# A change to a kernel

A Trainium2 kernel in raw Bass. Each change is traced through the code before it is run; then its result is given, and at the end why.

## The inputs

From the reference program:

~~~python
kernel_name = 'mk_decoder_preln_d4_seqx_r8_9e159d'
~~~

The reference program's inputs, by name, type and shape:

~~~text
x: float32 [8, 256, 128]
ctx_1024: float32 [8, 64, 128]
mask_1xSxS2_if1: int32 [1, 256, 64]
L0_attn_Wq: float32 [128, 128]
L0_attn_Wk: float32 [128, 128]
L0_attn_Wv: float32 [128, 128]
L0_attn_Wo: float32 [128, 128]
L0_attn_norm_w: float32 [16]
L0_xattn_Wq: float32 [128, 128]
L0_xattn_bq: float32 [128]
L0_xattn_Wk: float32 [128, 128]
L0_xattn_bk: float32 [128]
L0_xattn_Wv: float32 [128, 128]
L0_xattn_bv: float32 [128]
L0_xattn_Wo: float32 [128, 128]
L0_xattn_bo: float32 [128]
L0_ffn_weight: float32 [128, 128]
L0_ffn_bias: float32 [128]
L1_attn_W_kv: float32 [128, 32]
L1_attn_g_kv: float32 [32]
L1_attn_W_kdec: float32 [32, 128]
L1_attn_W_vdec: float32 [32, 128]
L1_attn_W_q: float32 [128, 64]
L1_attn_W_qdec: float32 [64, 128]
L1_attn_W_krope: float32 [128, 512]
L1_attn_W_qrope: float32 [64, 512]
L1_attn_W_o: float32 [128, 128]
L1_ffn_centroids: float32 [16, 128]
L1_ffn_expert_biases: float32 [16]
L1_ffn_Wr: float32 [16, 128, 128]
L1_ffn_br: float32 [16, 128]
L1_ffn_Ws: float32 [2, 128, 128]
L1_ffn_bs: float32 [2, 128]
L2_attn_q_proj_weight: float32 [128, 128]
L2_attn_k_proj_weight: float32 [128, 128]
L2_attn_v_proj_weight: float32 [128, 128]
L2_attn_o_proj_weight: float32 [128, 128]
L2_xattn_Wq: float32 [128, 128]
L2_xattn_bq: float32 [128]
L2_xattn_Wk: float32 [128, 128]
L2_xattn_bk: float32 [128]
L2_xattn_Wv: float32 [128, 128]
L2_xattn_bv: float32 [128]
L2_xattn_Wo: float32 [128, 128]
L2_xattn_bo: float32 [128]
L2_ffn_router_w: float32 [64, 128]
L2_ffn_e_bias: float32 [64]
L2_ffn_gate_w: float32 [64, 128, 64]
L2_ffn_up_w: float32 [64, 128, 64]
L2_ffn_down_w: float32 [64, 64, 128]
L2_ffn_sh_gate_w: float32 [128, 256]
L2_ffn_sh_up_w: float32 [128, 256]
L2_ffn_sh_down_w: float32 [256, 128]
L3_attn_wq: float32 [128, 128]
L3_attn_wk: float32 [128, 128]
L3_attn_wv: float32 [128, 128]
L3_attn_wo: float32 [128, 128]
L3_attn_norm1_w: float32 [128]
L3_attn_norm2_w: float32 [128]
L3_attn_w1: float32 [512, 128]
L3_attn_w2: float32 [128, 512]
L3_attn_w3: float32 [512, 128]
L3_xattn_Wq: float32 [128, 128]
L3_xattn_bq: float32 [128]
L3_xattn_Aq: float32 [16, 128]
L3_xattn_Bq: float32 [128, 16]
L3_xattn_Wf: float32 [256, 128]
L3_xattn_bf: float32 [256]
L3_xattn_Af: float32 [16, 128]
L3_xattn_Bf: float32 [256, 16]
L3_xattn_Wp: float32 [128, 128]
L3_xattn_bp: float32 [128]
L3_xattn_Ap: float32 [16, 128]
L3_xattn_Bp: float32 [128, 16]
L3_ffn_Wr: float32 [8, 128]
L3_ffn_W1: float32 [8, 512, 128]
L3_ffn_b1: float32 [8, 512]
L3_ffn_W2: float32 [8, 128, 512]
L3_ffn_b2: float32 [8, 128]
~~~

## The kernel

This version passes the check below. Parts that the changes do not touch are left out, as marked.

~~~python
from contextlib import ExitStack, contextmanager
import numpy as np
import concourse.bass as bass
from concourse import mybir
F32 = mybir.dt.float32
F32R = mybir.dt.float32r
BF16 = mybir.dt.bfloat16
I32 = mybir.dt.int32
ALU = mybir.AluOpType
ACT = mybir.ActivationFunctionType
X = mybir.AxisListType.X
ds = bass.ds
P = 128
B = 8
S = 256
T = S // P
TILES = B * T
C = 64
# ... lines 19 to 22 left out
        self.eng, self.sem, self.turn, self.per_turn, self.n = eng, sem, turn, per_turn, 0
# ... lines 24 to 34 left out
        def sem(what):
            sems.append(own.enter_context(nc.semaphore(f"{name}_{what}")))
            return sems[-1]
        def sb(what, shape, dtype=F32):
            return own.enter_context(nc.sbuf_tensor(f"{name}_{what}", shape, dtype))
# ... lines 40 to 89 left out
def linear_attention(nc, net):
    H, D, G = 8, 16, 2
    J = H // G
# ... lines 93 to 95 left out
    with layer(nc, "l0a") as (sem, sb):
# ... lines 97 to 101 left out
        v1 = sb("v1", [P, T, H, 32])
# ... lines 103 to 110 left out
        cleared = sem("cleared")
        vec, squares_ready, rms_ready = sem("vec"), sem("squares_ready"), sem("rms_ready")
        hT_psum, qkv_psum, s_psum = sem("hT_psum"), sem("qkv_psum"), sem("s_psum")
        o_psum, oTT_psum, onT_psum, y_psum = sem("o_psum"), sem("oTT_psum"), sem("onT_psum"), sem("y_psum")
# ... lines 115 to 119 left out
        v_ps = ps[:, 0, 0:T * P]
# ... lines 121 to 123 left out
        o_ps = ps[:, 6, :]
# ... lines 125 to 127 left out
        with nc.Block() as block:
            @block.gpsimd
            def _(pool):
                pool.memset(qT[:], 0.0).then_inc(cleared, 1)
                pool.memset(v1[:], 0.0).then_inc(cleared, 1)
                pool.wait_ge(cleared, 2)
                pool.memset(v1[:, :, :, D:D + 1], 1.0).then_inc(cleared, 1)
            @block.tensor
            def _(pe):
                pe.wait_ge(net.loaded["L0_attn"], 16)
                pe.wait_ge(net.loaded["consts"], 16)
                with pe.Fori(0, B) as b:
# ... lines 140 to 148 left out
                    for t in range(T):
                        last = pe.matmul(v_ps[:, t * P:(t + 1) * P], hT[:, t * P:(t + 1) * P], w["Wv"], start=True, stop=True)
# ... lines 151 to 160 left out
                    for g in range(G):
                        for k in range(T):
                            for j in range(J):
                                hd = g * J + j
                                if k == 0:
                                    out, rhs = o_ps[32 * j:32 * j + 32, g * S:(g + 1) * S], sT[:, hd, 0:S]
                                else:
                                    out, rhs = o_ps[32 * j:32 * j + 32, g * S + P:(g + 1) * S], sT[:, hd, S:S + P]
                                last = pe.matmul(out, v1[:, k, hd, :], rhs, start=(k == 0), stop=(k == T - 1))
                    last.then_inc(o_psum, 1)
# ... lines 171 to 185 left out
            def _(act):
                act.wait_ge(cleared, 3)
                with act.Fori(0, B) as b:
                    act.wait_ge(hT_psum, b + 1)
                    act.copy(hT[:], hT_ps).then_inc(hT_ready, 1)
                    act.wait_ge(qkv_psum, b + 1)
                    for j in range(J):
                        rows = slice(32 * j, 32 * j + 32)
                        act.copy(qT[rows, :, j, :], q_ps[rows, :].rearrange("p (g s) -> p g s", g=G)).then_inc(q_ready, 1)
                    act.wait_ge(s_psum, 3 * b + 3)
                    act.copy(sT[:, :, P:S], bank_pair(s_bank[2])).then_inc(s_full, 1)
                    act.wait_ge(o_psum, b + 1)
                    act.copy(oT[:], o_ps).then_inc(oT_ready, 1)
# ... lines 199 to 201 left out
                    act.copy(onT[:], onT_ps).then_inc(onT_ready, 1)
            @block.vector
            def _(dve):
# ... lines 205 to 207 left out
                dve.wait_ge(cleared, 3)
                norm_scales(dve, net, norm_step)
                dve.wait_ge(norm_step, NORM_STEPS)
                with dve.Fori(0, B) as b:
# ... lines 212 to 215 left out
                    dve.tensor_copy(v1[:, :, :, 0:D], v_ps.rearrange("p (t h d) -> p t h d", t=T, h=H)).then_inc(kv_ready, 1)
# ... lines 217 to 242 left out
H16, D8 = 16, 8
PAIRS = H16 // 2
SLOT = P // 2
def in_turn(eng, steps):
    def turn(b, behind=True, ahead=True):
        for lead, step in steps:
            if (lead < 0 and not behind) or (lead > 0 and not ahead):
                continue
            step(b + lead)
    for lead, step in steps:
        if lead > 0:
            step(0)
    turn(0, behind=False)
    with eng.Fori(1, B - 1) as b:
        turn(b)
    turn(B - 1, ahead=False)
    for lead, step in steps:
        if lead < 0:
            step(B - 1)
def is_first(b):
    return isinstance(b, int) and b == 0
def split_maxima(dve, b, nmax, nrest, mparts, m_step, m_ready):
    dve.tensor_copy(mparts[:, :, 0:H16], nmax[:]).then_inc(m_ready, 1)
    dve.wait_ge(m_ready, 3 * b + 1)
    dve.tensor_tensor(nrest[:], nmax[:], mparts[:, :, 0:H16], ALU.subtract).then_inc(m_step, 1)
    dve.wait_ge(m_step, b + 1)
    dve.tensor_copy(mparts[:, :, H16:2 * H16], nrest[:]).then_inc(m_ready, 1)
    dve.wait_ge(m_ready, 3 * b + 2)
    dve.tensor_tensor(mparts[:, :, 2 * H16:3 * H16], nrest[:], mparts[:, :, H16:2 * H16], ALU.subtract).then_inc(m_ready, 1)
class SplitProjections:
    dtype = BF16
    expands = 0
    scale = D8 ** -0.5
    K_PARTS, Q_PARTS = ((0, 0, 3), (1, 3, 6), (2, 6, 8)), ((0, 0, 8), (1, 1, 8), (2, 2, 6))
    def __init__(self, net, name, sem, sb, ps):
        self.net, self.w = net, net.weights[name]
        self.name = name
        self.rope = "cos" in self.w
        self.h = sb("h", [P, T, P])
        self.hT = sb("hT", [P, S])
        self.hT_ps = ps[:, 6, 0:S]
        self.v_ps = ps[:, 6, S:S + T * P]
        self.qk_ps = ps[:, 7, :]
        self.qk = sb("qk", [P, 2, T, P])
        self.rot = sb("rot", [P, 2, T, P]) if self.rope else None
        self.rest = sb("rest", [P, 2 * T * P])
        self.part = sb("part", [P, 3, 2, T * P], BF16)
        self.tok = sb("tok", [P, 2, T * H16, SLOT], BF16)
        self.h_ready, self.hT_psum, self.hT_ready = sem("h_ready"), sem("hT_psum"), sem("hT_ready")
        self.wait_slot = None
        self.qk_psum, self.v_psum, self.v_ready = sem("qk_psum"), sem("v_psum"), sem("v_ready")
        self.step, self.tok_ready = sem("prep_step"), sem("tok_ready")
        self.per_turn = 4 + (T + 3 if self.rope else 0)
        self.tok_psum, self.chunks = None, 2
    def pe_input(self, pe, b):
        pe.wait_ge(self.h_ready, T * (b + 1))
        pe.wait_ge(self.v_ready, b)
        for t in range(T):
            last = pe.transpose(self.hT_ps[:, t * P:(t + 1) * P], self.h[:, t, :], self.net.ident)
        last.then_inc(self.hT_psum, 1)
    def pe_project(self, pe, b):
        pe.wait_ge(self.hT_ready, b + 1)
        for n, w in enumerate(("Wq", "Wk")):
            for t in range(T):
                at = (n * T + t) * P
                last = pe.matmul(self.qk_ps[:, at:at + P], self.hT[:, t * P:(t + 1) * P], self.w[w], start=True, stop=True)
        last.then_inc(self.qk_psum, 1)
    def pe_values(self, pe, b):
        pe.wait_ge(self.hT_ready, b + 1)
        for t in range(T):
            last = pe.matmul(self.v_ps[:, t * P:(t + 1) * P], self.hT[:, t * P:(t + 1) * P], self.w["Wv"], start=True, stop=True)
        last.then_inc(self.v_psum, 1)
    def act_input(self, act, b):
        act.wait_ge(self.hT_psum, b + 1)
        act.copy(self.hT[:], self.hT_ps).then_inc(self.hT_ready, 1)
    def act_values(self, act, b, v1):
        act.wait_ge(self.v_psum, b + 1)
        act.copy(v1[:, :, :, 0:D8], self.v_ps.rearrange("p (t h d) -> p t h d", t=T, h=H16)).then_inc(self.v_ready, 1)
    def dve_input(self, dve, b):
        normalise(dve, self.net, b, self.h, self.h_ready)
    def dve_split(self, dve, b):
        own = Steps(dve, self.step, b, self.per_turn)
        dve.wait_ge(self.qk_psum, b + 1)
        source = self.qk_ps
        if self.rope:
            qk = self.qk_ps.rearrange("p (n t c) -> p n t c", n=2, t=T)
            for t in range(T):
                own.done(dve.tensor_tensor(self.qk[:, :, t, :], qk[:, :, t, :],
                                           self.w["cos"][:, t * P:(t + 1) * P].unsqueeze(1).to_broadcast([P, 2, P]), ALU.mult))
            swapped = self.qk_ps.rearrange("p (n c e) -> p n c e", n=2, e=2)
            sines = self.w["sin"].rearrange("p (c e) -> p c e", e=2)
            rot = self.rot[:].rearrange("p n t (c e) -> p n (t c) e", e=2)
# ... lines 335 to 352 left out
        for n, places in enumerate((self.Q_PARTS, self.K_PARTS)):
            for i, at, _ in places:
                part = self.part[:, i, n, :].rearrange("p (h d) -> p h d", d=D8)
                slots8 = self.tok[:, n, :, :].rearrange("p h (c d) -> p h c d", d=D8)
# ... lines 357 to 361 left out
                dve.tensor_copy(dst, part.unsqueeze(2).to_broadcast([P, T * H16, reps, D8])).then_inc(self.tok_ready, 1)
    TOK_PARTS = 6
def self_attention(nc, net, name, Projections, finish, finish_steps, before=None):
# ... lines 365 to 367 left out
    with layer(nc, name) as (sem, sb):
        prep = Projections(net, name, sem, sb, ps)
        norm_step, cleared = sem("norm_step"), sem("cleared")
        dt = prep.dtype
        qT = sb("qT", [P, PAIRS, S], dt)
        kT = sb("kT", [P, PAIRS, 2, S], dt)
        v1 = sb("v1", [P, T, H16, 32])
        pT0 = sb("pT0", [P, H16, S])
        pT1 = sb("pT1", [P, H16, P])
        nmax = sb("nmax", [P, T, H16])
        nrest = sb("nrest", [P, T, H16])
# ... lines 379 to 381 left out
        rden = sb("rden", [P, T * H16, 1])
        o = sb("o", [P, T * H16, D8])
# ... lines 384 to 386 left out
        prep.tok_psum = tok_psum
        assert prep.chunks == 2 * (2 if dt == F32 else 1)
        s1_psum, s1_read, m_step, m_ready = sem("s1_psum"), sem("s1_read"), sem("m_step"), sem("m_ready")
        mT_psum, mT_ready, s2_psum, s2_read = sem("mT_psum"), sem("mT_ready"), sem("s2_psum"), sem("s2_read")
        o_psum, oT_ready, oTT_psum, on_ready = sem("o_psum"), sem("oT_ready"), sem("oTT_psum"), sem("on_ready")
# ... lines 392 to 395 left out
        o_ps = ps[:, 4:6, :].rearrange("p a (g s) -> p (a g) s", s=S)
# ... lines 397 to 402 left out
            n, part = i // per, i % per
            pairs = PAIRS // per
            return n, part * pairs, pairs
        with nc.Block() as block:
            @block.gpsimd
            def _(pool):
                pool.memset(kT[:], 0.0).then_inc(cleared, 1)
                pool.memset(v1[:], 0.0).then_inc(cleared, 1)
                pool.memset(mparts[:], 0.0).then_inc(cleared, 1)
                pool.wait_ge(cleared, 3)
                pool.memset(v1[:, :, :, D8:D8 + 1], 1.0).then_inc(cleared, 1)
                if prep.expands:
                    prep.pool_clear(pool)
                    with pool.Fori(0, B) as b:
                        prep.pool_add(pool, b)
            @block.tensor
            def _(pe):
                pe.wait_ge(net.loaded[name], 16)
                def last_exponentials(b, i):
                    if not is_first(b):
                        pe.wait_ge(s2_read, 6 * b - 1 + i)
                prep.wait_slot = lambda _, b, i: last_exponentials(b, i)
                def operand_turn(b):
                    pe.wait_ge(prep.tok_ready, prep.TOK_PARTS * (b + 1))
                    for i in range(n_chunks):
                        n, g0, pairs = chunk(i)
                        out = slot(i).rearrange("p a c -> p (a c)").bitcast(dt)
                        if i < 2:
                            if prep.expands:
                                pe.wait_ge(prep.r_read, 4 * b + 2 * i + 2)
                            else:
                                last_exponentials(b, i)
                        else:
                            pe.wait_ge(operands, n_chunks * b + i - 1)
                        for g in range(pairs):
                            for t in range(T):
                                pair = prep.tok[:, n, t * H16 + 2 * (g0 + g):t * H16 + 2 * (g0 + g) + 2, :]
                                last = pe.transpose(out[:, g * S + t * P:g * S + (t + 1) * P],
# ... lines 441 to 446 stand in the diff
                            pe.wait_ge(s1_read, 6 * b + i - 1)
                        for a in range(2):
                            out = slot(i)[:, a, :]
                            if i < 2:
                                for c in range(2):
                                    g = 4 * i + 2 * a + c
                                    pe.matmul(out[:, c * S:(c + 1) * S], qT[:, g, 0:P], kT[:, g, :, 0:P],
                                              start=(c == 0), stop=False)
                                last = pe.matmul(out, ident_bf, net.late_keys[:], start=False, stop=True)
                            else:
                                g = 2 * (i - 2) + a
                                pe.matmul(out, qT[:, g, P:S], kT[:, g, :, :], start=True, stop=False)
# ... lines 459 to 464 stand in the diff
                    prep.pe_values(pe, b)
                def exponent_turn(b):
                    pe.wait_ge(m_ready, 3 * (b + 1))
                    pe.wait_ge(oT_ready, b)
                    for t in range(T):
                        last = pe.transpose(mT_ps[:, t * P:(t + 1) * P], mparts[:, t, :], ident_bf)
                    last.then_inc(mT_psum, 1)
                    pe.wait_ge(mT_ready, b + 1)
                    for i in range(6):
                        if i < 2:
                            pe.wait_ge(s1_read, 6 * b + 5 + i)
                        else:
                            pe.wait_ge(s2_read, 6 * b + i - 1)
                        for a in range(2):
                            out = slot(i)[:, a, :]
                            if i < 4:
                                g = 2 * i + a
                                for j in range(2):
                                    pe.matmul(out[:, j * S:(j + 1) * S], kT[:, g, j, 0:P], qT[:, g, :], start=(j == 0), stop=False)
                                    pe.matmul(out[:, j * S:(j + 1) * S], net.of_head[:, 2 * g + j, :], mT[:], start=False, stop=False)
                                last = pe.matmul(out.rearrange("p (j s) -> p j s", j=2)[:, :, 0:P], ident_bf,
                                                 net.early_queries[:, 0:S].rearrange("p (j s) -> p j s", j=2), start=False, stop=True)
                            else:
                                for c in range(4):
                                    hd = 8 * (i - 4) + 4 * a + c
                                    pe.matmul(out[:, c * P:(c + 1) * P], kT[:, hd // 2, hd % 2, P:S], qT[:, hd // 2, P:S], start=(c == 0), stop=False)
# ... lines 491 to 509 stand in the diff
                        for g in range(4):
                            last = pe.transpose(oTT_ps[:, t, g * P:(g + 1) * P], oT[:, g, t * P:(t + 1) * P], ident)
                    last.then_inc(oTT_psum, 1)
                def final_turn(b):
                    pe.wait_ge(on_ready, b + 1)
                    for t in range(T):
                        last = pe.transpose(onT_ps[:, t * P:(t + 1) * P],
                                            o[:, t * H16:(t + 1) * H16, :].rearrange("p h d -> p (h d)"), ident)
                    last.then_inc(onT_psum, 1)
                    pe.wait_ge(onT_ready, b + 1)
# ... lines 520 to 527 stand in the diff
            def _(act):
                act.wait_ge(cleared, 4)
                def operand_turn(b):
                    for i in range(n_chunks):
                        n, g0, pairs = chunk(i)
                        src = slot(i).rearrange("p a c -> p (a c)").bitcast(dt)[:, 0:pairs * S].rearrange("p (g s) -> p g s", g=pairs)
                        act.wait_ge(tok_psum, n_chunks * b + i + 1)
                        if n == 0:
                            act.copy(qT[:, g0:g0 + pairs, :], src).then_inc(operands, 1)
                        else:
                            act.copy(kT[0:SLOT, g0:g0 + pairs, 0, :], src[0:SLOT])
                            act.copy(kT[SLOT:P, g0:g0 + pairs, 1, :], src[SLOT:P]).then_inc(operands, 1)
                def exponent_turn(b):
                    act.wait_ge(mT_psum, b + 1)
                    act.copy(mT[:], mT_ps).then_inc(mT_ready, 1)
                    for i in range(6):
                        act.wait_ge(s2_psum, 6 * b + i + 1)
                        if i < 4:
                            out, shape = pT0[:, 4 * i:4 * i + 4, :], 2
                        else:
                            out, shape = pT1[:, 8 * (i - 4):8 * (i - 4) + 8, :], 4
                        act.activation(out, slot(i).rearrange("p a (h s) -> p (a h) s", h=shape), ACT.Exp,
                                       scale=prep.scale).then_inc(s2_read, 1)
                def output_turn(b):
                    act.wait_ge(o_psum, b + 1)
                    act.copy(oT[:], o_ps).then_inc(oT_ready, 1)
# ... lines 554 to 561 stand in the diff
            def _(dve):
                dve.wait_ge(net.loaded[name], 16)
                dve.wait_ge(cleared, 4)
                if prep.expands:
                    dve.wait_ge(prep.tok_clear, 2)
                norm_scales(dve, net, norm_step)
                if before:
                    before(dve, prep, sem("before_step"))
                def score_turn(b):
                    for i in range(6):
                        dve.wait_ge(s1_psum, 6 * b + i + 1)
# ... lines 573 to 577 left out
                                          negate=True).then_inc(s1_read, 1)
                    dve.wait_ge(s1_read, 6 * (b + 1))
                    split_maxima(dve, b, nmax, nrest, mparts, m_step, m_ready)
                def rows_turn(b):
                    dve.wait_ge(oTT_psum, b + 1)
                    ov = oTT_ps.rearrange("p t (h e) -> p (t h) e", e=32)
                    dve.reciprocal(rden[:], ov[:, :, D8:D8 + 1]).then_inc(inverted, 1)
                    dve.wait_ge(inverted, b + 1)
                    dve.tensor_tensor(o[:], ov[:, :, 0:D8], rden[:].to_broadcast([P, T * H16, D8]), ALU.mult).then_inc(on_ready, 1)
                def final_turn(b):
                    dve.wait_ge(y_psum, b + 1)
# ... lines 589 to 595 stand in the diff
    self_attention(nc, net, "L2_attn", SplitProjections, residual, RESIDUAL_STEPS)
def residual_biased(own, net, b, y, bias):
    dve = own.eng
    x2 = net.x[:, ds(b * T, T), :]
    own.done(dve.tensor_tensor(x2, x2, y, ALU.add))
    own.settle()
    own.done(dve.tensor_tensor(x2, x2, bias.unsqueeze(1).to_broadcast([P, T, P]), ALU.add))
    own.settle()
    for t in range(T):
        own.done(dve.bn_stats(net.stats[:, ds(b * T + t, 1), :], net.x[:, ds(b * T + t, 1), :]))
def cross_attention(nc, net, name):
    w = net.weights[name]
    lora = "Aq" in w
    scale = D8 ** -0.5
    R = 16
    ident, ident_bf = net.ident, net.ident_bf
    ps = net.psum
    with layer(nc, name) as (sem, sb):
        norm_step, cleared = sem("norm_step"), sem("cleared")
# ... lines 615 to 619 left out
        kb = sb("kb", [P, H16, C])
        vb = sb("vb", [P, PAIRS, 32])
        pT = sb("pT", [P, PAIRS, S])
        nmax, nrest = sb("nmax", [P, T, H16]), sb("nrest", [P, T, H16])
# ... lines 624 to 626 left out
        o = sb("o", [P, T * PAIRS, 2, D8])
        onT = sb("onT", [P, S])
        k_psum, k_ready, v_psum, v_ready = sem("k_psum"), sem("k_ready"), sem("v_psum"), sem("v_ready")
# ... lines 630 to 634 left out
        mT_psum, mT_ready, s2_psum, s2_read = sem("mT_psum"), sem("mT_ready"), sem("s2_psum"), sem("s2_read")
        o_psum, oT_ready, oTT_psum, on_ready = sem("o_psum"), sem("oT_ready"), sem("oTT_psum"), sem("on_ready")
# ... lines 637 to 640 left out
        o_ps = ps[:, 4, :].rearrange("p (g s) -> p g s", s=S)
# ... lines 642 to 646 left out
        with nc.Block() as block:
            @block.gpsimd
            def _(pool):
                pool.memset(vb[:], 0.0).then_inc(cleared, 1)
                pool.memset(mparts[:], 0.0).then_inc(cleared, 1)
                pool.wait_ge(cleared, 2)
                pool.memset(vb[0:C, :, 2 * D8:2 * D8 + 1], 1.0).then_inc(cleared, 1)
                pool.memset(vb[C:P, :, 2 * D8 + 1:2 * D8 + 2], 1.0).then_inc(cleared, 1)
                def keys_turn(b):
                    pool.wait_ge(s2_psum, 2 * b)
                    pool.wait_ge(vb_ready, 2 * b)
                    pool.tensor_tensor(kb[:], kT[:, ds(b * C, C)].unsqueeze(1).to_broadcast([P, H16, C]),
                                       net.head_rows.unsqueeze(2).to_broadcast([P, H16, C]), ALU.mult).then_inc(kb_ready, 1)
                def values_turn(b):
                    pool.wait_ge(o_psum, b)
                    pool.wait_ge(kb_ready, b + 1)
                    for j in range(2):
                        pool.wait_ge(vb_ready, 2 * b + j)
                        rows = slice(C * j, C * j + C)
                        pool.tensor_copy(vb[rows, :, D8 * j:D8 * j + D8],
                                         v[rows, ds(b, 1), :].rearrange("p a (g j d) -> p (a g) j d", j=2, d=D8)[:, :, j, :]).then_inc(vb_ready, 1)
                pool.wait_ge(k_ready, 1)
                pool.wait_ge(v_ready, B)
                in_turn(pool, [(0, values_turn), (1, keys_turn)])
            @block.tensor
            def _(pe):
# ... lines 673 to 680 left out
                for b in range(B):
                    if b >= 2:
                        pe.wait_ge(v_ready, b - 1)
# ... lines 684 to 703 left out
                def score_turn(b):
                    pe.wait_ge(q_ready, b + 1)
                    pe.wait_ge(kb_ready, b + 1)
                    pe.wait_ge(s2_read, 2 * b)
# ... lines 708 to 714 left out
                def exponent_turn(b):
# ... lines 716 to 732 left out
                def output_turn(b):
                    pe.wait_ge(s2_read, 2 * (b + 1))
                    pe.wait_ge(vb_ready, 2 * (b + 1))
                    for g in range(PAIRS):
                        j = g % 4
                        last = pe.matmul(o_ps[32 * j:32 * j + 32, g // 4, :], vb[:, g, :], pT[:, g, :], start=True, stop=True)
                    last.then_inc(o_psum, 1)
# ... lines 740 to 762 left out
                in_turn(pe, [(0, score_turn), (-1, output_turn), (0, exponent_turn), (-1, rows_turn),
                             (1, input_turn), (-1, final_turn), (1, query_turn)])
            @block.scalar
            def _(act):
                act.wait_ge(net.loaded[name], 16)
                act.wait_ge(cleared, 4)
                if lora:
# ... lines 770 to 772 left out
                    for j in range(2):
                        last = act.copy(net.low2[:, :, j * C:(j + 1) * C], low[:].rearrange("p (b c) -> p b c", c=C))
# ... lines 775 to 777 left out
                def input_turn(b):
                    act.wait_ge(hT_psum, b + 1)
                    act.copy(hT[:], hT_ps).then_inc(hT_ready, 1)
# ... lines 781 to 786 left out
                def exponent_turn(b):
                    act.wait_ge(mT_psum, b + 1)
                    act.copy(mT[:], mT_ps).then_inc(mT_ready, 1)
                    for i in range(2):
                        act.wait_ge(s2_psum, 2 * b + i + 1)
                        act.activation(pT[:, 4 * i:4 * i + 4, :], slot(i).rearrange("p a (c s) -> p (a c) s", c=2), ACT.Exp,
                                       scale=scale).then_inc(s2_read, 1)
                def output_turn(b):
                    act.wait_ge(o_psum, b + 1)
                    act.copy(oT[:], o_ps).then_inc(oT_ready, 1)
                def final_turn(b):
                    act.wait_ge(onT_psum, b + 1)
                    act.copy(onT[:], onT_ps).then_inc(onT_ready, 1)
# ... lines 800 to 802 left out
                in_turn(act, [(-1, output_turn), (0, exponent_turn), (1, input_turn), (-1, final_turn), (1, query_turn)])
            @block.vector
            def _(dve):
                dve.wait_ge(net.loaded[name], 16)
                dve.wait_ge(cleared, 4)
                norm_scales(dve, net, norm_step)
                for b in range(B):
                    dve.wait_ge(v_psum, b + 1)
                    dve.tensor_tensor(v[:, b, :], ps[:, 3 + b % 2, 0:P], w["bv"], ALU.add).then_inc(v_ready, 1)
                def input_turn(b):
                    normalise(dve, net, b, h, h_ready)
                def score_turn(b):
# ... lines 815 to 820 left out
                def rows_turn(b):
                    dve.wait_ge(oTT_psum, b + 1)
                    ov = oTT_ps.rearrange("p (g e) -> p g e", e=32)
                    dve.reciprocal(rden[:], ov[:, :, 2 * D8:2 * D8 + 2]).then_inc(inverted, 1)
                    dve.wait_ge(inverted, b + 1)
                    dve.tensor_tensor(o[:], ov[:, :, 0:2 * D8].rearrange("p g (j d) -> p g j d", j=2),
                                      rden[:].unsqueeze(3).to_broadcast([P, T * PAIRS, 2, D8]), ALU.mult).then_inc(on_ready, 1)
# ... lines 828 to 832 left out
                in_turn(dve, [(0, score_turn), (1, input_turn), (-1, rows_turn), (-1, final_turn)])
# ... lines 834 to 965 left out
def mixture(nc, net, name, E=0, take=0, groups=0, normed=None, M=1, kind="gated", shared=0, rows=None):
# ... lines 967 to 974 left out
    with layer(nc, name) as (sem, sb):
# ... lines 976 to 994 left out
        with nc.Block() as block:
# ... lines 996 to 1002 left out
            def _(pool):
# ... lines 1004 to 1010 left out
                with pool.Fori(0, B) as b:
# ... lines 1012 to 1019 left out
            def _(pe):
# ... lines 1021 to 1039 left out
                in_turn(pe, [(1, rows_turn)] + [(0, weights_turn)] * bool(E))
            @block.scalar
            def _(act):
                def rows_turn(b):
# ... lines 1044 to 1047 left out
                    act.copy(hT[:], hT_ps).then_inc(hT_ready, 1)
                    if E:
                        router.scalar(act, b, logits)
                def weights_turn(b):
                    act.wait_ge(wT_psum, b + 1)
                    act.copy(wT[:, ds(b * S, S)], wT_ps).then_inc(wT_ready, 1)
                in_turn(act, [(1, rows_turn)] + [(0, weights_turn)] * bool(E))
            @block.vector
            def _(dve):
# ... lines 1057 to 1074 left out
                in_turn(dve, [(1, rows_turn)] + [(0, weights_turn)] * bool(E))
# ... lines 1076 to 1112 left out
        def turns(body):
            body(0, True, False)
            if TURNS > 2:
                with body.eng.Fori(1, TURNS - 1) as i:
                    body(i, False, False)
            body(TURNS - 1, False, True)
        with nc.Block() as block:
            if E:
                @block.sync
                def _(sp):
# ... lines 1123 to 1131 left out
                    with sp.Fori(0, TURNS - 1) as i:
# ... lines 1133 to 1220 left out
            def high_split(eng, copy):
                def split_next(i, k):
                    eng.wait_ge(wt_loaded[k], 16 * (i + 1))
                    if not (is_first(i) and k == 0):
                        eng.wait_ge(down_done, fixed + (i * 2 + k - 1) * group_steps)
                    copy(wt_high[k][:], wt[k][:, 0:M * unit]).then_inc(wt_split[k], 1)
# ... lines 1227 to 1234 left out
            def _(act):
                def high(s, c):
                    act.wait_ge(hidden_ready, s + 1)
                    act.copy(hid_high[:, c, :], hidden[:, c, :]).then_inc(hid_high_ready, 1)
# ... lines 1239 to 1251 left out
                if split:
                    all_steps(act, gated_step if gated else gelu_step, (), high_split(act, act.copy) if E else None, close)
            @block.vector
            def _(dve):
# ... lines 1256 to 1286 left out
                elif kind == "gelu":
# ... lines 1288 to 1317 left out
        with nc.Block() as block:
# ... lines 1319 to 1326 left out
            def _(act):
                for c in range(CHUNKS):
                    if kind == "linear":
                        act.activation(yT[:, c, :], ps[:, c, :], ACT.Identity, bias=shared_bias[:]).then_inc(yT_ready, 1)
                    else:
                        act.copy(yT[:, c, :], ps[:, c, :]).then_inc(yT_ready, 1)
# ... lines 1333 to 1349 left out
def whole_cross(nc, net, name):
# ... lines 1351 to 1355 left out
    with layer(nc, name) as (sem, sb):
# ... lines 1357 to 1368 left out
        k_psum, k_ready, v_psum, v_ready, mask_ready = sem("k_psum"), sem("k_ready"), sem("v_psum"), sem("v_ready"), sem("mask_ready")
# ... lines 1370 to 1372 left out
        o_psum, oT_ready, y_psum, tail_step = sem("o_psum"), sem("oT_ready"), sem("y_psum"), sem("tail_step")
        tail_steps = RESIDUAL_STEPS + (1 if projected else 0)
        hT_ps, q_ps, s_ps = ps[:, 0, 0:S], ps[:, 1, 0:S], ps[:, 2, 0:T * C]
        pT_ps, o_ps, y_ps = ps[0:C, 3, 0:S], ps[:, 4, 0:S], ps[:, 5, 0:T * P]
        last_use = o_psum if projected else y_psum
        with nc.Block() as block:
            @block.gpsimd
            def _(pool):
                if projected:
                    pool.wait_ge(v_ready, B)
                with pool.Fori(0, B) as b:
# ... lines 1384 to 1386 left out
            def _(pe):
                if projected:
                    pe.wait_ge(net.loaded[name], 16)
                    pe.matmul(ps[:, 6, :], w["Wk"], net.ctxT[:], start=True, stop=True).then_inc(k_psum, 1)
                    for b in range(B):
                        if b >= 2:
                            pe.wait_ge(v_ready, b - 1)
                        pe.matmul(ps[0:C, 3 + b % 2, 0:P], net.ctxT[:, b * C:(b + 1) * C], w["Wv"], start=True, stop=True).then_inc(v_psum, 1)
                    pe.wait_ge(v_ready, B)
# ... lines 1396 to 1405 left out
                def score_turn(b):
# ... lines 1407 to 1415 left out
                def output_turn(b):
                    pe.wait_ge(pT_ready, b + 1)
                    pe.wait_ge(vb_ready, b + 1)
                    pe.wait_ge(tail_step, tail_steps * b)
                    if projected:
                        pe.matmul(o_ps, vb[:], pT[:], start=True, stop=True).then_inc(o_psum, 1)
                    else:
                        for t in range(T):
                            last = pe.matmul(y_ps[:, t * P:(t + 1) * P], pT[:, t * P:(t + 1) * P], vb[:], start=True, stop=True)
                        last.then_inc(y_psum, 1)
# ... lines 1426 to 1431 left out
                in_turn(pe, [(0, score_turn), (-1, probs_turn), (1, input_turn), (-1, output_turn), (1, query_turn), (-1, final_turn)])
            @block.scalar
            def _(act):
# ... lines 1435 to 1438 left out
                def input_turn(b):
                    act.wait_ge(hT_psum, b + 1)
                    act.wait_ge(s_psum, b)
                    act.copy(hT[:], hT_ps).then_inc(hT_ready, 1)
# ... lines 1443 to 1446 left out
                def score_turn(b):
# ... lines 1448 to 1450 left out
                def probs_turn(b):
                    act.wait_ge(pT_psum, b + 1)
                    act.copy(pT[:], pT_ps).then_inc(pT_ready, 1)
                def final_turn(b):
                    if projected:
                        act.wait_ge(o_psum, b + 1)
                        act.copy(oT[:], o_ps).then_inc(oT_ready, 1)
                in_turn(act, [(-1, probs_turn), (1, input_turn), (-1, final_turn), (1, query_turn), (0, score_turn)])
            @block.vector
            def _(dve):
                norm_scales(dve, net, norm_step)
                if projected:
# ... lines 1463 to 1467 left out
                    for b in range(B):
                        dve.wait_ge(v_psum, b + 1)
                        dve.tensor_tensor(v[:, b, :], ps[0:C, 3 + b % 2, 0:P], w["bv"][0:C], ALU.add).then_inc(v_ready, 1)
# ... lines 1471 to 1473 left out
                def score_turn(b):
# ... lines 1475 to 1501 left out
                in_turn(dve, [(0, score_turn), (1, input_turn), (-1, final_turn), (0, normed_turn)])
# ... lines 1503 to 1517 left out
def quantised_linear(nc, net):
# ... lines 1519 to 1522 left out
    with layer(nc, "L0_ffn") as (sem, sb):
# ... lines 1524 to 1538 left out
        with nc.Block() as block:
# ... lines 1540 to 1544 left out
            def _(pe):
                with pe.Fori(0, B) as b:
# ... lines 1547 to 1555 left out
            def _(act):
                with act.Fori(0, B) as b:
                    act.wait_ge(hqT_psum, b + 1)
                    act.copy(hqT[:], hqT_ps).then_inc(hqT_ready, 1)
            @block.vector
            def _(dve):
                norm_scales(dve, net, norm_step)
                with dve.Fori(0, TILES) as n:
# ... lines 1564 to 1586 left out
                with dve.Fori(0, B) as b:
# ... lines 1588 to 1598 left out
class LowRankProjections:
    dtype = F32
    expands = 1
    Q_RANK, KV_RANK, ROPE = 64, 32, 32
    scale = (D8 + ROPE) ** -0.5
# ... lines 1604 to 1606 left out
    def __init__(self, net, name, sem, sb, ps):
        self.net, self.w, self.ps = net, net.weights[name], ps
        R = self.Q_RANK + self.KV_RANK
        self.R = R
        self.h, self.hT, self.cT = sb("h", [P, T, P]), sb("hT", [P, S]), sb("cT", [P, S])
        self.c = sb("c", [P, T, P])
        self.sq, self.ms, self.root, self.tmp = sb("sq", [P, T, self.KV_RANK]), sb("ms", [P, T]), sb("root", [P, T]), sb("tmp", [P, T])
        self.tok = sb("tok", [P, 2, T * H16, SLOT])
        self.rot = sb("rot", [P, 2, T, H16, self.ROPE])
        self.hT_ps, self.v_ps = ps[:, 6, 0:S], ps[:, 6, S:S + T * P]
        self.c_ps = ps[:, 6, S:2 * S].rearrange("p (t c) -> p t c", t=T)
        self.cT_ps, self.qk_ps = ps[:, 6, 0:S], ps[:, 7, :]
        self.h_ready, self.hT_psum, self.hT_ready = sem("h_ready"), sem("hT_psum"), sem("hT_ready")
        self.c_psum, self.c_ready, self.cT_psum, self.cT_ready = sem("c_psum"), sem("c_ready"), sem("cT_psum"), sem("cT_ready")
        self.qk_psum, self.r_psum, self.r_read, self.rotated = sem("qk_psum"), sem("r_psum"), sem("r_read"), sem("rotated")
        self.v_psum, self.v_ready, self.step = sem("v_psum"), sem("v_ready"), sem("prep_step")
        self.tok_ready, self.tok_clear, self.qk_read = sem("tok_ready"), sem("tok_clear"), sem("qk_read")
        self.tok_psum = None
    def pool_clear(self, pool):
        pool.memset(self.tok[:], 0.0).then_inc(self.tok_clear, 1)
        pool.memset(self.c[:], 0.0).then_inc(self.tok_clear, 1)
    def pool_add(self, pool, b):
        for t in range(T):
            pool.wait_ge(self.rotated, T * b + t + 1)
            for n in range(2):
                part = self.tok[:, n, t * H16:(t + 1) * H16, D8:D8 + self.ROPE]
                pool.tensor_tensor(part, part, self.rot[:, n, t, :, :], ALU.add).then_inc(self.tok_ready, 1)
    def pe_input(self, pe, b):
        pe.wait_ge(self.h_ready, T * (b + 1))
        pe.wait_ge(self.v_ready, b)
        for t in range(T):
            last = pe.transpose(self.hT_ps[:, t * P:(t + 1) * P], self.h[:, t, :], self.net.ident)
        last.then_inc(self.hT_psum, 1)
    def pe_project(self, pe, b):
        pe.wait_ge(self.hT_ready, b + 1)
        for t in range(T):
            last = pe.matmul(self.c_ps[:, t, 0:self.R], self.hT[:, t * P:(t + 1) * P], self.w["Wlow"], start=True, stop=True)
        last.then_inc(self.c_psum, 1)
    def pe_expand(self, pe, b):
        pe.wait_ge(self.c_ready, 2 * (b + 1))
        for t in range(T):
            last = pe.transpose(self.cT_ps[:, t * P:(t + 1) * P], self.c[:, t, :], self.net.ident)
        last.then_inc(self.cT_psum, 1)
        pe.wait_ge(self.cT_ready, b + 1)
# ... lines 1651 to 1656 left out
            self.wait_slot(pe, b, t)
            pe.matmul(self.ps[:, 2 * t, :], self.cT[:, t * P:(t + 1) * P], self.w["Wq_rope"], start=True, stop=True)
            pe.matmul(self.ps[:, 2 * t + 1, :], self.hT[:, t * P:(t + 1) * P], self.w["Wk_rope"], start=True, stop=True).then_inc(self.r_psum, 1)
    def pe_values(self, pe, b):
        for t in range(T):
            last = pe.matmul(self.v_ps[:, t * P:(t + 1) * P], self.cT[:, t * P:(t + 1) * P], self.w["Wv"], start=True, stop=True)
        last.then_inc(self.v_psum, 1)
    def act_input(self, act, b):
        act.wait_ge(self.hT_psum, b + 1)
        act.wait_ge(self.r_psum, T * b)
        act.copy(self.hT[:], self.hT_ps).then_inc(self.hT_ready, 1)
    def act_expand(self, act, b):
        act.wait_ge(self.cT_psum, b + 1)
        act.copy(self.cT[:], self.cT_ps).then_inc(self.cT_ready, 1)
    def act_values(self, act, b, v1):
        act.wait_ge(self.v_psum, b + 1)
        act.copy(v1[:, :, :, 0:D8], self.v_ps.rearrange("p (t h d) -> p t h d", t=T, h=H16)).then_inc(self.v_ready, 1)
    def dve_input(self, dve, b):
        normalise(dve, self.net, b, self.h, self.h_ready)
    def dve_split(self, dve, b):
        own = Steps(dve, self.step, b, 4 + ROOT_STEPS)
        kv = self.c[:, :, self.Q_RANK:self.R]
        dve.wait_ge(self.c_psum, b + 1)
        own.done(dve.tensor_copy(self.c[:, :, 0:self.R], self.c_ps[:, :, 0:self.R]))
        own.settle()
        own.done(dve.tensor_tensor(self.sq[:], kv, kv, ALU.mult))
        own.settle()
        own.done(dve.tensor_reduce(self.ms[:], self.sq[:], X, ALU.add))
        own.settle()
        own.done(dve.tensor_scalar(self.ms[:], self.ms[:], 1.0 / self.KV_RANK, self.EPS, ALU.mult, ALU.add))
# ... lines 1687 to 1691 left out
    def dve_expand(self, dve, b):
# ... lines 1693 to 1695 left out
        dve.tensor_copy(self.tok[:, :, :, 0:D8], self.qk_ps.rearrange("p (n h d) -> p n h d", n=2, d=D8)).then_inc(self.qk_read, 1)
        for t in range(T):
# ... lines 1698 to 1701 left out
            for n in range(2):
                dve.tensor_tensor(self.tok[:, n, t * H16:(t + 1) * H16, D8:D8 + self.ROPE], raw[:, n],
                                  cos.unsqueeze(1).to_broadcast([P, H16, self.ROPE]), ALU.mult).then_inc(self.qk_read, 1)
            if t == 0:
                dve.wait_ge(self.tok_ready, self.TOK_PARTS * b)
            for to, source in ((0, half), (half, 0)):
                last = dve.tensor_tensor(self.rot[:, :, t, :, to:to + half], raw[:, :, :, source:source + half],
                                         sin[:, to:to + half].unsqueeze(1).unsqueeze(1).to_broadcast([P, 2, H16, half]), ALU.mult)
# ... lines 1710 to 1715 left out
class NormedProjections(SplitProjections):
# ... lines 1717 to 1733 left out
    def dve_input(self, dve, b):
        normalise(dve, self.net, b, self.plain, self.plain_step)
        dve.wait_ge(self.plain_step, T * (b + 1))
        for t in range(T):
            dve.scalar_tensor_tensor(self.h[:, t, :], self.plain[:, t, :], self.net.root2[:, ds(b * T + t, 1)], self.w["norm1_w"],
                                     ALU.mult, ALU.mult).then_inc(self.h_ready, 1)
# ... lines 1740 to 1781 left out
def l3_attention(nc, net):
    self_attention(nc, net, "L3_attn", NormedProjections, kept_rows, KEPT_STEPS,
                   before=lambda dve, prep, sem: prep.before(dve, sem))
# ... lines 1785 to 1791 left out
def prologue(nc, net, held):
# ... lines 1793 to 1805 left out
    with layer(nc, "prologue") as (sem, sb):
        moments, made, ctx_loaded, ctx_psum, ctx_ready = sem("moments"), sem("made"), sem("ctx_loaded"), sem("ctx_psum"), sem("ctx_ready")
        with nc.Block() as block:
# ... lines 1809 to 1832 left out
            def _(act):
                act.wait_ge(ctx_psum, 1)
                act.copy(net.ctxT[:], net.psum[:, 0, :]).then_inc(ctx_ready, 1)
                act.wait_ge(ctx_ready, 1)
                for j in range(2):
                    act.copy(net.ctxT2[:, :, j * C:(j + 1) * C], net.ctxT[:].rearrange("p (b c) -> p b c", c=C)).then_inc(ctx_ready, 1)
            @block.vector
            def _(dve):
                dve.wait_ge(net.loaded["x"], 32)
                with dve.Fori(0, TILES) as n:
# ... lines 1843 to 1976 left out
def expert_layouts(a, name):
    if name == "L1_ffn":
        return a["L1_ffn_Wr"].transpose(2, 0, 1)
    if name == "L2_ffn":
        E, D, H = a["L2_ffn_gate_w"].shape
# ... lines 1982 to 2021 left out
~~~

## The check

Each version is built for the chip and then run in the instruction-level simulator with its race detector on. The run must end, and the outputs must be finite and agree with the reference within bounds. A version can fail by a data race, a semaphore race, a deadlock, NaN or inf, wrong values, a read of memory that it has not written, or a refusal by the build. The simulator fills memory that was never written with NaN and refuses most reads of bytes that still belong to an earlier tile.

## Change 1, to the kernel above

~~~diff
--- before.py
+++ after.py
@@ -441,6 +441,7 @@
                                                     pair.rearrange("p h c -> p (h c)"), ident if dt == F32 else ident_bf)
                         last.then_inc(tok_psum, 1)
                 def score_turn(b):
+                    last_batch = isinstance(b, int) and b == B - 1
                     pe.wait_ge(operands, n_chunks * (b + 1))
                     for i in range(6):
                         if i >= 2:
@@ -459,6 +460,14 @@
                                 last = pe.matmul(out.rearrange("p (j s) -> p j s", j=2)[:, :, P:S], ident_bf,
                                                  net.late_keys[:, 0:S].rearrange("p (j s) -> p j s", j=2), start=False, stop=True)
                         last.then_inc(s1_psum, 1)
+                        if i == 1:
+                            value_turn(b)
+                        elif i >= 2 and not is_first(b):
+                            output_group(b - 1, i - 2)
+                        if not last_batch and i == 3:
+                            prep.pe_input(pe, b + 1)
+                        if not last_batch and i == 5:
+                            prep.pe_project(pe, b + 1)
                 def value_turn(b):
                     if not is_first(b):
                         pe.wait_ge(tail_step, finish_steps * (b - 1))
@@ -491,19 +500,24 @@
                                     pe.matmul(out[:, c * P:(c + 1) * P], net.of_head[:, hd, :], mT[:, P:S], start=False, stop=False)
                                 last = pe.matmul(out, ident_bf, net.early_queries[:], start=False, stop=True)
                         last.then_inc(s2_psum, 1)
-                def output_turn(b):
-                    pe.wait_ge(s2_read, 6 * (b + 1))
-                    pe.wait_ge(prep.v_ready, b + 1)
-                    for g in range(4):
-                        for k in range(T):
-                            for j in range(4):
-                                hd = 4 * g + j
-                                if k == 0:
-                                    out, rhs = o_ps[32 * j:32 * j + 32, g, :], pT0[:, hd, :]
-                                else:
-                                    out, rhs = o_ps[32 * j:32 * j + 32, g, P:S], pT1[:, hd, :]
-                                last = pe.matmul(out, v1[:, k, hd, :], rhs, start=(k == 0), stop=(k == T - 1))
-                    last.then_inc(o_psum, 1)
+                def output_group(b, g):
+                    if g == 0:
+                        pe.wait_ge(s2_read, 6 * (b + 1))
+                        pe.wait_ge(prep.v_ready, b + 1)
+                    for k in range(T):
+                        for j in range(4):
+                            hd = 4 * g + j
+                            if k == 0:
+                                out, rhs = o_ps[32 * j:32 * j + 32, g, :], pT0[:, hd, :]
+                            else:
+                                out, rhs = o_ps[32 * j:32 * j + 32, g, P:S], pT1[:, hd, :]
+                            last = pe.matmul(out, v1[:, k, hd, :], rhs, start=(k == 0), stop=(k == T - 1))
+                    if g == 3:
+                        last.then_inc(o_psum, 1)
+                def last_output_turn(b):
+                    if isinstance(b, int) and b == B - 1:
+                        for g in range(4):
+                            output_group(b, g)
                 def rows_turn(b):
                     pe.wait_ge(oT_ready, b + 1)
                     for t in range(T):
@@ -520,8 +534,9 @@
                     for t in range(T):
                         last = pe.matmul(y_ps[:, t * P:(t + 1) * P], onT[:, t * P:(t + 1) * P], w["Wo"], start=True, stop=True)
                     last.then_inc(y_psum, 1)
-                in_turn(pe, [(0, score_turn), (-1, output_turn), (0, value_turn),
-                             (1, lambda b: prep.pe_input(pe, b)), (1, lambda b: prep.pe_project(pe, b)), (0, exponent_turn),
+                prep.pe_input(pe, 0)
+                prep.pe_project(pe, 0)
+                in_turn(pe, [(0, score_turn), (-1, last_output_turn), (0, exponent_turn),
                              (-1, rows_turn)] + [(1, lambda b: prep.pe_expand(pe, b))] * prep.expands
                              + [(1, operand_turn), (-1, final_turn)])
             @block.scalar
@@ -554,8 +569,8 @@
                 def final_turn(b):
                     act.wait_ge(onT_psum, b + 1)
                     act.copy(onT[:], onT_ps).then_inc(onT_ready, 1)
-                in_turn(act, [(-1, output_turn), (0, lambda b: prep.act_values(act, b, v1)),
-                              (1, lambda b: prep.act_input(act, b)), (0, exponent_turn)]
+                in_turn(act, [(0, lambda b: prep.act_values(act, b, v1)),
+                              (1, lambda b: prep.act_input(act, b)), (-1, output_turn), (0, exponent_turn)]
                              + [(1, lambda b: prep.act_expand(act, b))] * prep.expands
                              + [(1, operand_turn), (-1, final_turn)])
             @block.vector
@@ -589,7 +604,7 @@
                     own = Steps(dve, tail_step, b, finish_steps)
                     finish(own, net, b, y_ps.rearrange("p (t d) -> p t d", t=T))
                     own.close()
-                in_turn(dve, [(0, score_turn), (1, lambda b: prep.dve_input(dve, b)),
+                in_turn(dve, [(1, lambda b: prep.dve_input(dve, b)), (0, score_turn),
                               (1, lambda b: prep.dve_split(dve, b)), (-1, rows_turn)]
                              + [(1, lambda b: prep.dve_expand(dve, b))] * prep.expands + [(-1, final_turn)])
 def l2_attention(nc, net):
~~~

### Trace

1. The diff, hunk by hunk.
 - PE `score_turn`: adds `last_batch`, a Python test on `b`.
 - Same function, inside `for i in range(6)`: adds `value_turn(b)` at i=1, `output_group(b - 1, i - 2)` at i=2..5, `pe_input(b + 1)` at i=3 and `pe_project(b + 1)` at i=5. Touches bank 6 (`hT_ps`, `v_ps`), bank 7 (`qk_ps`), banks 4-5 (`o_ps`), `v1`, `pT0`, `pT1`, and `v_psum`, `hT_psum`, `qk_psum`, `o_psum`.
 - `output_turn` becomes `output_group(b, g)` plus `last_output_turn`. The waits sit in g=0 and the increment in g=3.
 - PE `in_turn`: `pe_input(0)` and `pe_project(0)` are issued ahead; value and input steps leave the list.
 - ACT `in_turn`: `act_values(b)` and `act_input(b+1)` move ahead of `output_turn(b-1)`.
 - DVE `in_turn`: `dve_input(b+1)` moves ahead of `score_turn(b)`.

2. Which batches get their outputs? Turn 0 has integer b=0, so `is_first` holds and no group is issued. In the `Fori` turns 1..6, `b` is not an int, so groups 0..3 of batch b-1 are issued (batches 0..5). Turn 7 issues batch 6. `last_output_turn(6)` in turn 7 does nothing, and the trailing `step(B - 1)` issues batch 7. Each batch gives one `o_psum` increment, 8 in total. Batch coverage is complete.

3. Inputs: `pe_input(0)` comes before `in_turn`. Turns 0..6 issue `pe_input(1)`..`pe_input(7)`, and turn 7 has `last_batch` true. This makes 8 calls, and the same holds for `pe_project`. The prologue order stays input, project, (expand), operand, so the counts agree.

4. Can the new waits form a cycle? In turn 1, PE at i=3 waits `v_ready` ≥ 2 (`pe_input(2)`: `wait_ge(self.v_ready, b)` with b=2). That comes from `act_values(1)`, ACT's first step in turn 1, which waits `v_psum` ≥ 2, given by PE at i=1. `h_ready` ≥ 3T comes from `dve_input(2)`, now ahead of `score_turn(1)` on DVE. At i=5, `pe_project(2)` waits `hT_ready` ≥ 3 from `act_input(2)`, which ACT reaches before its `o_psum` wait. The g=0 wait, `s2_read` ≥ 6, comes from ACT's exponent turn 0. Value turn 1 waits `tail_step` ≥ 0. In turn 2 it waits for the tail of batch 0, the last DVE step of turn 1. No cycle appears in the printed lines.

5. Does the earlier `dve_input(b+1)` overwrite `h` while `pe_input(b)` reads it? In the preceding DVE turn, `dve_split(b)` does `dve.wait_ge(self.qk_psum, b + 1)`. That increment sits on the last matmul of `pe_project(b)`, issued after the transposes of `pe_input(b)`. The Trainium skill's TensorE page states that matmuls complete in program order, so those reads are finished. In the low-rank form, `c_psum` plays the same part. Closed for `h`; the body of `normalise` is left out.

6. Is `hT` overwritten while `pe_values(b)` reads it? `act_input(b+1)` waits `hT_psum` ≥ b+2, incremented at i=3, after the value matmuls issued at i=1. Closed by the same in-order completion.

7. Is bank 6 shared safely between `v_ps` read by ACT and `hT_ps` written by PE? `pe_input(b+1)` waits `v_ready` ≥ b+1, which is the end of ACT's copy out of `v_ps`. Closed.

8. Who orders `v1`? It is a single buffer: `v1 = sb("v1", [P, T, H16, 32])`, with no batch index. The writer is ACT: `act.copy(v1[:, :, :, 0:D8], self.v_ps...)`, whose one wait is `act.wait_ge(self.v_psum, b + 1)`. The readers are PE: `pe.matmul(out, v1[:, k, hd, :], rhs, ...)` in the output groups.
 Before the change, PE ran `output_turn(b-1)` and then `value_turn(b)`. The `v_psum` increment for b therefore followed every read of batch b-1's values. ACT's `output_turn(b-1)`, with its `o_psum` ≥ b wait, also preceded `act_values(b)`. That made two orderings on one hazard.
 After it, turn 1 on PE goes: scores i=0, scores i=1, `value_turn(1)` (`v_psum` reaches 2), scores i=2 (behind `s1_read` ≥ 7), `output_group(0, 0)` reading `v1` for batch 0, and so on to group 3 at i=5.
 ACT in turn 1 begins with `act_values(1)`: `v_psum` ≥ 2 passes and the copy writes batch 1's values into `v1[:, :, :, 0:8]`. `o_psum` ≥ 1 is awaited only later, in `output_turn(0)`.

9. Does any other wait keep ACT's copy behind those reads? `output_group(0, 0)` waits `s2_read` ≥ 6 and `v_ready` ≥ 1. Both counts were reached in turn 0, and `v_ready` ≥ 1 is only a lower bound that batch 1's copy does not violate. No increment goes from an output group to ACT except `o_psum` at g=3, and ACT waits for that after the copy. `pe_input(2)` at i=3 waits `v_ready` ≥ 2, so groups 2 and 3 of batch 0 are ordered after the overwrite and certainly read batch 1's values. Groups 0 and 1 (i=2 and i=3, before `pe_input`) have no order against the copy at all: PE reads and ACT writes the same SBUF bytes with neither waiting on the other.

10. A middle trip, b=4: `v_psum` reaches 5 at i=1 and ACT writes batch 4 into `v1`. Groups 0 and 1 of batch 3 race with that write, while groups 2 and 3 follow `v_ready` ≥ 5 and use the wrong batch. At turn 7, with `last_batch`, `pe_input` is absent, so all four groups of batch 6 are unordered. Batch 7's trailing groups are sound, as no later value copy exists.

11. Do `pT0` and `pT1` share the fault? ACT's `exponent_turn(b)` comes after `output_turn(b-1)`, which waits `o_psum` ≥ b, the last group's increment. Closed.

12. `o_ps` banks 4-5: group writes for b-1 come after PE's `final_turn(b-2)`, which waited `on_ready`, and after the `oT_ready` ≥ b-1 wait in `rows_turn(b-2)`. The banks of `mT_ps`, `oTT_ps`, `onT_ps` and `y_ps` are in lines left out, so nothing is claimed for their new neighbours.

13. Forecast: moving `value_turn(b)` ahead of the output groups of b-1 removes both orderings on the single `v1`. The first occurrence is in turn 1 of the first `self_attention` layer. Groups 0 and 1 against ACT's copy are unordered on every schedule, so the race detector should report that pair. Wrong values from groups 2 and 3 are certain too, but would show only when outputs are compared at the end. A deadlock is not indicated. The race on `v1` ranks first.

Verdict before the run: it fails with a data race (chance of passing: 3 in 100).

### Result

The version failed with a data race.

~~~text
RaceCondition: Single-core race (core 0)
WRITE(L1_attn_v1) without proper synchronization with prior op READ(L1_attn_v1) which is PE instruction #648, but this WRITE is only synchronized with PE instructions through #643.
Prior Instruction I-1397 :  PE Matmult wait:S[L1_attn_v_ready]>=R[PE_PE_in_turn_fori_1357_i_snap_1360] out=[dt.float32@psum_set+2048:[[4096, 32], [1, 256]]] in=[dt.float32@L1_attn_pT0_set:[[4096, 128], [1, 256]], dt.float32@L1_attn_v1_set:[[1024, 128], [1, 32]]] start_tensor_calc=True stop_tensor_calc=False tile_size=(128, 32) tile_position=(0, 0)  layer=L1_attn
Current Instruction I-1912 : ACT TensorCopy wait:S[L1_attn_v_psum]>=R[Activation_tmp_1909] out=[dt.float32@L1_attn_v1_set:[[1024, 128], [32, 32], [1, 8]]] in=[dt.float32@psum_set+3328:[[4096, 128], [1, 256]]]  update:S[L1_attn_v_ready]++1 layer=L1_attn
~~~

## Trying a fix

Steps 8 and 9 found it. ACT's I-1912 is the `act_values` copy into `L1_attn_v1`, covered through PE #643. The unprotected read, I-1397, is PE #648: `output_group`'s first matmul, carrying the `v_ready` wait. The `v_psum` increment must follow all four groups.

~~~diff
--- before.py
+++ after.py
@@ -461,9 +461,10 @@
                                                  net.late_keys[:, 0:S].rearrange("p (j s) -> p j s", j=2), start=False, stop=True)
                         last.then_inc(s1_psum, 1)
-                        if i == 1:
+                        if i in (2, 3) and not is_first(b):
+                            for g in range(2 * i - 4, 2 * i - 2):
+                                output_group(b - 1, g)
+                        if i == 3:
                             value_turn(b)
-                        elif i >= 2 and not is_first(b):
-                            output_group(b - 1, i - 2)
-                        if not last_batch and i == 3:
+                        if not last_batch and i == 4:
                             prep.pe_input(pe, b + 1)
                         if not last_batch and i == 5:
~~~

All four groups of `b - 1` now precede `value_turn(b)`, so `v_psum` at `b + 1` covers every read of the old `v1`. `pe_input(b + 1)` follows at i=4, after the value step that its `v_ready` wait needs, and `pe_project` stays at i=5; no cycle results. Counts and buffers are unchanged. The remaining risk is a hidden fault in the reordered DVE or ACT steps or left-out PSUM layouts, which seems small. Chance of passing: 88 in 100.

The patched version passed the check.

The run confirms that `v_psum` now follows all four groups of `b - 1` and that the regrouped waits deadlock nowhere; it was simulated, not run on a chip. The patch cures the fault. It gives up `value_turn(b)` at i=1, one output group per score chunk, and `pe_input` at i=3. "The `v_psum` increment must follow all four groups" is too strong: ACT could wait on `o_psum`, with `pe_input` behind group 3.

## Why change 1 failed

The deciding rule is in the code and the message: a write over another engine's earlier reads needs a wait, direct or through other waits, on an increment that the last of them carries or that is ordered after it. Before the change, PE's order of `output_turn` ahead of `value_turn`, and ACT's `o_psum` wait ahead of `act_values`, both supplied it; the diff reversed each of them on its own engine.

A chip would be harmed. The Trainium skill's overview calls unsynchronised concurrent access a real hazard, and by the failing code groups 2 and 3 always follow the overwrite in turns 1 to 6, where `pe_input(b + 1)` is issued (not run).

The trace in hindsight. The forecast was right. Steps 8 and 9 decided it and hold. Step 13 is false in one clause: moving `value_turn(b)` removes only PE's ordering, and the other was removed by moving `act_values` ahead of `output_turn` in ACT's list. The second fault, in which groups 2 and 3 read the next batch's values because `pe_input(b + 1)` waits `v_ready` ≥ b+1 between groups 1 and 2, is absent from the patched version: `value_turn(b)` and `pe_input(b + 1)` both come after group 3. Step 5 left the body of `normalise` open and step 12 the left-out bank views; the patched version, which keeps the reordered ACT and DVE turns, passed the simulator.

To carry over. When a producer step is moved ahead of the previous batch's consumers, check each single-buffered tensor between them: where another engine does the old reads, the overwriting engine must wait, directly or through other waits, on an increment that the last old read carries or that is ordered after it, and nothing that comes behind that wait may be needed to reach the increment.
